# Feed-forward attention: zero fill of the padded query stack split by sequence, and diagonal tiles of the first head pair built on GpSimd

A Trainium2 kernel in raw Bass, reviewed for correctness before it was run.

## The reference

~~~python
import numpy as np
import jax
import jax.numpy as jnp
def _softmax(x, axis=-1):
    return jax.nn.softmax(x, axis=axis)
def _gelu(x):
    return jax.nn.gelu(x, approximate=True)
def _silu(x):
    return jax.nn.silu(x)
def _sigmoid(x):
    return jax.nn.sigmoid(x)
def _layernorm(x, axis=-1, eps=1e-05):
    m = jnp.mean(x, axis=axis, keepdims=True)
    v = jnp.var(x, axis=axis, keepdims=True)
    return (x - m) / jnp.sqrt(v + eps)
def _scatter_add(tgt, idx, src, axis=0):
    return tgt.at[idx].add(src)
def _segment_sum(src, seg, n):
    return jax.ops.segment_sum(src, seg, n)
kernel_name = 'mk_hybrid_d1_jaxref_r8_ef65d2'
def setup_inputs(seed: int=0):
    np.random.seed(seed)
    _w = jnp.asarray
    def _L0_attn_a_setup():
        import jax, jax.numpy as jnp
        import numpy as np
        EMBED_DIM = 128
        NUM_HEADS = 16
        HEAD_DIM = EMBED_DIM // NUM_HEADS
        SCALE = HEAD_DIM ** (-0.5)
        B, N = (2, 256)
        key = jax.random.key(seed)
        k1, k2, k3 = jax.random.split(key, 3)
        x = jax.random.normal(k1, (B, N, EMBED_DIM), dtype=jnp.float32)
        w_qkv = jax.random.normal(k2, (EMBED_DIM, 3 * EMBED_DIM), dtype=jnp.float32) * EMBED_DIM ** (-0.5)
        b_qkv = jnp.zeros((3 * EMBED_DIM,), dtype=jnp.float32)
        w_proj = jax.random.normal(k3, (EMBED_DIM, EMBED_DIM), dtype=jnp.float32) * EMBED_DIM ** (-0.5)
        b_proj = jnp.zeros((EMBED_DIM,), dtype=jnp.float32)
        return {'x': x, 'w_qkv': w_qkv, 'b_qkv': b_qkv, 'w_proj': w_proj, 'b_proj': b_proj}
    _L0_attn_a_in = _L0_attn_a_setup()
    def _L0_attn_b_setup():
        import jax, jax.numpy as jnp
        import numpy as np
        B, T, D, H, R = (4, 512, 128, 16, 32)
        DH = D // H
        key = jax.random.key(seed)
        ks = jax.random.split(key, 5)
        s = 0.02
        return {'x': jax.random.normal(ks[0], (B, T, D), dtype=jnp.float32), 'Wq': jax.random.normal(ks[1], (D, D), dtype=jnp.float32) * s, 'bq': jnp.zeros((D,), dtype=jnp.float32), 'Wd': jax.random.normal(ks[2], (D, R), dtype=jnp.float32) * s, 'bd': jnp.zeros((R,), dtype=jnp.float32), 'Wu': jax.random.normal(ks[3], (R, 2 * D), dtype=jnp.float32) * s, 'bu': jnp.zeros((2 * D,), dtype=jnp.float32), 'Wo': jax.random.normal(ks[4], (D, D), dtype=jnp.float32) * s, 'bo': jnp.zeros((D,), dtype=jnp.float32)}
    _L0_attn_b_in = _L0_attn_b_setup()
    def _L0_ffn_setup():
        import jax, jax.numpy as jnp
        import numpy as np
        DIM = 128
        DEPTH = 2
        HEADS = 8
        DIM_HEAD = 64
        WINDOW = 64
        INNER = HEADS * DIM_HEAD
        HID = int(DIM * 4 * 2 / 3)
        B, N = (2, 1024)
        QK_SCALE = 8.0
        def shift_token(t):
            t1, t2 = jnp.split(t, 2, axis=-1)
            t2 = jnp.pad(t2, ((0, 0), (1, 0), (0, 0)))[:, :-1]
            return jnp.concatenate([t1, t2], axis=-1)
        def l2norm(t):
            return t / jnp.clip(jnp.linalg.norm(t, axis=-1, keepdims=True), 1e-12)
        def rotate_half(x):
            x1, x2 = jnp.split(x, 2, axis=-1)
            return jnp.concatenate([-x2, x1], axis=-1)
        def rotary_xpos(q, k):
            n = q.shape[-2]
            half_idx = jnp.arange(0, DIM_HEAD, 2, dtype=jnp.float32)
            inv_freq = 1.0 / 10000.0 ** (half_idx / DIM_HEAD)
            t = jnp.arange(n, dtype=jnp.float32)
            freqs = t[:, None] * inv_freq[None, :]
            freqs = jnp.concatenate([freqs, freqs], axis=-1)
            base = (half_idx + 0.4 * DIM_HEAD) / (1.4 * DIM_HEAD)
            power = (t - n // 2) / float(WINDOW // 2)
            scale = base[None, :] ** power[:, None]
            scale = jnp.concatenate([scale, scale], axis=-1)
            cos, sin = (jnp.cos(freqs), jnp.sin(freqs))
            q = q * cos * scale + rotate_half(q) * sin * scale
            k = k * cos / scale + rotate_half(k) * sin / scale
            return (q, k)
        def local_attention(q, k, v):
            b, h, n, d = q.shape
            w = n // WINDOW
            bq = q.reshape(b, h, w, WINDOW, d) * QK_SCALE
            bk = k.reshape(b, h, w, WINDOW, d)
            bv = v.reshape(b, h, w, WINDOW, d)
            def look_around(t):
                p = jnp.pad(t, ((0, 0), (0, 0), (1, 0), (0, 0), (0, 0)))
                return jnp.concatenate([p[:, :, :w], p[:, :, 1:]], axis=3)
            bk, bv = (look_around(bk), look_around(bv))
            bt = jnp.arange(n).reshape(w, WINDOW)
            btp = jnp.pad(bt, ((1, 0), (0, 0)), constant_values=-1)
            btk = jnp.concatenate([btp[:w], btp[1:]], axis=1)
            sim = jnp.einsum('bhwid,bhwjd->bhwij', bq, bk)
            i = bt[:, :, None]
            j = btk[:, None, :]
            mask = (i < j) | (i > j + WINDOW) | (j == -1)
            sim = jnp.where(mask, -jnp.finfo(sim.dtype).max, sim)
            attn = jax.nn.softmax(sim, axis=-1)
            out = jnp.einsum('bhwij,bhwjd->bhwid', attn, bv)
            return out.reshape(b, h, n, d)
        def _layer(x, wqkv, qs, ksc, wo, lg, lb, w1, b1, w2, b2):
            b, n, _ = x.shape
            h = shift_token(x)
            qkv = h @ wqkv
            q, k, v = jnp.split(qkv, 3, axis=-1)
            to_heads = lambda t: t.reshape(b, n, HEADS, DIM_HEAD).transpose(0, 2, 1, 3)
            q, k, v = (to_heads(q), to_heads(k), to_heads(v))
            q = l2norm(q) * qs
            k = l2norm(k) * ksc
            q, k = rotary_xpos(q, k)
            o = local_attention(q, k, v)
            o = o.transpose(0, 2, 1, 3).reshape(b, n, INNER)
            x = x + o @ wo
            h = shift_token(x)
            mu = h.mean(-1, keepdims=True)
            var = h.var(-1, keepdims=True)
            h = (h - mu) / jnp.sqrt(var + 1e-05) * lg + lb
            h = h @ w1 + b1
            a, g = jnp.split(h, 2, axis=-1)
            h = a * jax.nn.gelu(g, approximate=False)
            x = x + h @ w2 + b2
            return x
        key = jax.random.key(seed)
        ks = jax.random.split(key, 6)
        return {'x': jax.random.normal(ks[0], (B, N, DIM), jnp.float32), 'wqkv': jax.random.normal(ks[1], (DEPTH, DIM, 3 * INNER), jnp.float32) * 0.02, 'q_scale': jnp.ones((DEPTH, DIM_HEAD), jnp.float32), 'k_scale': jnp.ones((DEPTH, DIM_HEAD), jnp.float32), 'wo': jax.random.normal(ks[2], (DEPTH, INNER, DIM), jnp.float32) * 0.02, 'ln_g': jnp.ones((DEPTH, DIM), jnp.float32), 'ln_b': jnp.zeros((DEPTH, DIM), jnp.float32), 'w1': jax.random.normal(ks[3], (DEPTH, DIM, 2 * HID), jnp.float32) * 0.02, 'b1': jnp.zeros((DEPTH, 2 * HID), jnp.float32), 'w2': jax.random.normal(ks[4], (DEPTH, HID, DIM), jnp.float32) * 0.02, 'b2': jnp.zeros((DEPTH, DIM), jnp.float32)}
    _L0_ffn_in = _L0_ffn_setup()
    _d = {'L0_attn_a_x': _L0_attn_a_in['x'], 'L0_attn_a_w_qkv': _L0_attn_a_in['w_qkv'], 'L0_attn_a_b_qkv': _L0_attn_a_in['b_qkv'], 'L0_attn_a_w_proj': _L0_attn_a_in['w_proj'], 'L0_attn_a_b_proj': _L0_attn_a_in['b_proj'], 'L0_attn_b_Wq': _L0_attn_b_in['Wq'], 'L0_attn_b_bq': _L0_attn_b_in['bq'], 'L0_attn_b_Wd': _L0_attn_b_in['Wd'], 'L0_attn_b_bd': _L0_attn_b_in['bd'], 'L0_attn_b_Wu': _L0_attn_b_in['Wu'], 'L0_attn_b_bu': _L0_attn_b_in['bu'], 'L0_attn_b_Wo': _L0_attn_b_in['Wo'], 'L0_attn_b_bo': _L0_attn_b_in['bo'], 'L0_ffn_wqkv': _L0_ffn_in['wqkv'], 'L0_ffn_q_scale': _L0_ffn_in['q_scale'], 'L0_ffn_k_scale': _L0_ffn_in['k_scale'], 'L0_ffn_wo': _L0_ffn_in['wo'], 'L0_ffn_ln_g': _L0_ffn_in['ln_g'], 'L0_ffn_ln_b': _L0_ffn_in['ln_b'], 'L0_ffn_w1': _L0_ffn_in['w1'], 'L0_ffn_b1': _L0_ffn_in['b1'], 'L0_ffn_w2': _L0_ffn_in['w2'], 'L0_ffn_b2': _L0_ffn_in['b2']}
    _x0 = _d['L0_attn_a_x']
    _d['L0_attn_a_x'] = jax.random.normal(jax.random.fold_in(jax.random.key(seed), 1), (4, 512, 128), dtype=_x0.dtype)
    del _x0
    return _d
def reference(L0_attn_a_x, L0_attn_a_w_qkv, L0_attn_a_b_qkv, L0_attn_a_w_proj, L0_attn_a_b_proj, L0_attn_b_Wq, L0_attn_b_bq, L0_attn_b_Wd, L0_attn_b_bd, L0_attn_b_Wu, L0_attn_b_bu, L0_attn_b_Wo, L0_attn_b_bo, L0_ffn_wqkv, L0_ffn_q_scale, L0_ffn_k_scale, L0_ffn_wo, L0_ffn_ln_g, L0_ffn_ln_b, L0_ffn_w1, L0_ffn_b1, L0_ffn_w2, L0_ffn_b2):
    def _L0_attn_a_ref(x, w_qkv, b_qkv, w_proj, b_proj):
        import jax, jax.numpy as jnp
        import numpy as np
        EMBED_DIM = 128
        NUM_HEADS = 16
        HEAD_DIM = EMBED_DIM // NUM_HEADS
        SCALE = HEAD_DIM ** (-0.5)
        B, N = (2, 256)
        b, n, c = x.shape
        qkv = x @ w_qkv + b_qkv
        qkv = qkv.reshape(b, n, 3, NUM_HEADS, HEAD_DIM)
        qkv = jnp.transpose(qkv, (2, 0, 3, 1, 4))
        q, k, v = (qkv[0], qkv[1], qkv[2])
        attn = jnp.einsum('bhnd,bhmd->bhnm', q, k) * SCALE
        attn = jax.nn.softmax(attn, axis=-1)
        out = jnp.einsum('bhnm,bhmd->bhnd', attn, v)
        out = jnp.transpose(out, (0, 2, 1, 3)).reshape(b, n, c)
        return out @ w_proj + b_proj
    def _L0_attn_b_ref(x, Wq, bq, Wd, bd, Wu, bu, Wo, bo):
        import jax, jax.numpy as jnp
        import numpy as np
        B, T, D, H, R = (4, 512, 128, 16, 32)
        DH = D // H
        b, t = (x.shape[0], x.shape[1])
        q = (x @ Wq + bq).reshape(b, t, H, DH)
        kv = ((x @ Wd + bd) @ Wu + bu).reshape(b, t, H, 2 * DH)
        k, v = (kv[..., :DH], kv[..., DH:])
        q = jax.nn.elu(q) + 1.0
        k = jax.nn.elu(k) + 1.0
        context = jnp.einsum('bthd,bthe->bhde', k, v)
        out = jnp.einsum('bthd,bhde->bthe', q, context)
        k_sum = k.sum(axis=1)
        z = 1.0 / (jnp.einsum('bthd,bhd->bth', q, k_sum) + 1e-06)
        out = out * z[..., None]
        return out.reshape(b, t, D) @ Wo + bo
    def _L0_ffn_ref(x, wqkv, q_scale, k_scale, wo, ln_g, ln_b, w1, b1, w2, b2):
        import jax, jax.numpy as jnp
        import numpy as np
        DIM = 128
        DEPTH = 2
        HEADS = 8
        DIM_HEAD = 64
        WINDOW = 64
        INNER = HEADS * DIM_HEAD
        HID = int(DIM * 4 * 2 / 3)
        B, N = (2, 1024)
        QK_SCALE = 8.0
        def shift_token(t):
            t1, t2 = jnp.split(t, 2, axis=-1)
            t2 = jnp.pad(t2, ((0, 0), (1, 0), (0, 0)))[:, :-1]
            return jnp.concatenate([t1, t2], axis=-1)
        def l2norm(t):
            return t / jnp.clip(jnp.linalg.norm(t, axis=-1, keepdims=True), 1e-12)
        def rotate_half(x):
            x1, x2 = jnp.split(x, 2, axis=-1)
            return jnp.concatenate([-x2, x1], axis=-1)
        def rotary_xpos(q, k):
            n = q.shape[-2]
            half_idx = jnp.arange(0, DIM_HEAD, 2, dtype=jnp.float32)
            inv_freq = 1.0 / 10000.0 ** (half_idx / DIM_HEAD)
            t = jnp.arange(n, dtype=jnp.float32)
            freqs = t[:, None] * inv_freq[None, :]
            freqs = jnp.concatenate([freqs, freqs], axis=-1)
            base = (half_idx + 0.4 * DIM_HEAD) / (1.4 * DIM_HEAD)
            power = (t - n // 2) / float(WINDOW // 2)
            scale = base[None, :] ** power[:, None]
            scale = jnp.concatenate([scale, scale], axis=-1)
            cos, sin = (jnp.cos(freqs), jnp.sin(freqs))
            q = q * cos * scale + rotate_half(q) * sin * scale
            k = k * cos / scale + rotate_half(k) * sin / scale
            return (q, k)
        def local_attention(q, k, v):
            b, h, n, d = q.shape
            w = n // WINDOW
            bq = q.reshape(b, h, w, WINDOW, d) * QK_SCALE
            bk = k.reshape(b, h, w, WINDOW, d)
            bv = v.reshape(b, h, w, WINDOW, d)
            def look_around(t):
                p = jnp.pad(t, ((0, 0), (0, 0), (1, 0), (0, 0), (0, 0)))
                return jnp.concatenate([p[:, :, :w], p[:, :, 1:]], axis=3)
            bk, bv = (look_around(bk), look_around(bv))
            bt = jnp.arange(n).reshape(w, WINDOW)
            btp = jnp.pad(bt, ((1, 0), (0, 0)), constant_values=-1)
            btk = jnp.concatenate([btp[:w], btp[1:]], axis=1)
            sim = jnp.einsum('bhwid,bhwjd->bhwij', bq, bk)
            i = bt[:, :, None]
            j = btk[:, None, :]
            mask = (i < j) | (i > j + WINDOW) | (j == -1)
            sim = jnp.where(mask, -jnp.finfo(sim.dtype).max, sim)
            attn = jax.nn.softmax(sim, axis=-1)
            out = jnp.einsum('bhwij,bhwjd->bhwid', attn, bv)
            return out.reshape(b, h, n, d)
        def _layer(x, wqkv, qs, ksc, wo, lg, lb, w1, b1, w2, b2):
            b, n, _ = x.shape
            h = shift_token(x)
            qkv = h @ wqkv
            q, k, v = jnp.split(qkv, 3, axis=-1)
            to_heads = lambda t: t.reshape(b, n, HEADS, DIM_HEAD).transpose(0, 2, 1, 3)
            q, k, v = (to_heads(q), to_heads(k), to_heads(v))
            q = l2norm(q) * qs
            k = l2norm(k) * ksc
            q, k = rotary_xpos(q, k)
            o = local_attention(q, k, v)
            o = o.transpose(0, 2, 1, 3).reshape(b, n, INNER)
            x = x + o @ wo
            h = shift_token(x)
            mu = h.mean(-1, keepdims=True)
            var = h.var(-1, keepdims=True)
            h = (h - mu) / jnp.sqrt(var + 1e-05) * lg + lb
            h = h @ w1 + b1
            a, g = jnp.split(h, 2, axis=-1)
            h = a * jax.nn.gelu(g, approximate=False)
            x = x + h @ w2 + b2
            return x
        for l in range(DEPTH):
            x = _layer(x, wqkv[l], q_scale[l], k_scale[l], wo[l], ln_g[l], ln_b[l], w1[l], b1[l], w2[l], b2[l])
        return x
    x = L0_attn_a_x
    x = x + _L0_attn_a_ref(_layernorm(x, axis=-1), L0_attn_a_w_qkv, L0_attn_a_b_qkv, L0_attn_a_w_proj, L0_attn_a_b_proj)
    x = x + _L0_ffn_ref(_layernorm(x, axis=-1), L0_ffn_wqkv, L0_ffn_q_scale, L0_ffn_k_scale, L0_ffn_wo, L0_ffn_ln_g, L0_ffn_ln_b, L0_ffn_w1, L0_ffn_b1, L0_ffn_w2, L0_ffn_b2)
    x = x + _L0_attn_b_ref(_layernorm(x, axis=-1), L0_attn_b_Wq, L0_attn_b_bq, L0_attn_b_Wd, L0_attn_b_bd, L0_attn_b_Wu, L0_attn_b_bu, L0_attn_b_Wo, L0_attn_b_bo)
    x = x + _L0_ffn_ref(_layernorm(x, axis=-1), L0_ffn_wqkv, L0_ffn_q_scale, L0_ffn_k_scale, L0_ffn_wo, L0_ffn_ln_g, L0_ffn_ln_b, L0_ffn_w1, L0_ffn_b1, L0_ffn_w2, L0_ffn_b2)
    return x
_drawn_inputs = setup_inputs
def setup_inputs(seed=0):
    import zlib
    import numpy as np
    out = dict(_drawn_inputs(seed))
    spreads = {'L0_attn_a_b_qkv': (0.0, 0.1),
     'L0_attn_a_b_proj': (0.0, 0.1),
     'L0_attn_b_bq': (0.0, 2.0),
     'L0_attn_b_bd': (0.0, 0.8),
     'L0_attn_b_bu': (0.0, 0.714),
     'L0_attn_b_bo': (0.0, 0.355),
     'L0_ffn_q_scale': (1.0, 0.6),
     'L0_ffn_k_scale': (1.0, 0.6),
     'L0_ffn_ln_g': (1.0, 0.6),
     'L0_ffn_ln_b': (0.0, 0.8),
     'L0_ffn_b1': (0.0, 0.8),
     'L0_ffn_b2': (0.0, 0.1)}
    factors = {'L0_attn_b_Wq': 26.051,
     'L0_attn_b_Wd': 8.0,
     'L0_attn_b_Wu': 8.0,
     'L0_attn_b_Wo': 5.178,
     'L0_ffn_w1': 3.74,
     'L0_ffn_w2': 3.676}
    for name, (base, spread) in spreads.items():
        noise = np.random.default_rng([zlib.crc32(name.encode()), seed]).standard_normal(out[name].shape)
        drawn = base * np.exp(spread * noise) if base else spread * noise
        out[name] = jnp.asarray(drawn.astype(out[name].dtype))
    for name, factor in factors.items():
        out[name] = (out[name] * factor).astype(out[name].dtype)
    return out
~~~

## The kernel before

This version passed the check below.

Parts that the change does not touch are left out, as marked.

~~~python
from contextlib import ExitStack
import numpy as np
import concourse.bass as bass
from concourse import mybir
F32 = mybir.dt.float32
F32R = mybir.dt.float32r
BF16 = mybir.dt.bfloat16
ACT = mybir.ActivationFunctionType
ALU = mybir.AluOpType
AX_X = mybir.AxisListType.X
P = 128
T = 512
NB = 2
BANKS = 8
HA, DA = 16, 8
RUNS = [(0, 2), (0, 1), (0, 0), (1, 2), (2, 2)]
SLOTS = 9
ROWS = 2
VCOLS = 12
GUARD_ROW = SLOTS * DA
LAG = 3
HW, DW, WIN = 8, 64, 64
PAIRS = HW // 2
SPAN = P + WIN
HID = 341
HID_BLOCKS = [(0, 128), (128, 128), (256, HID - 256)]
MASKED = -1e30
LN_EPS = 1e-5
EXP_AND_LN, SQRT, GELU = "natural_log_exp_and_others", "sqrt_and_others", "gelu_and_others"
_WIDTHS = [("ident", P), ("center", P), ("mean", 1), ("cosq", T), ("sinq", T), ("cosk", T), ("sink", T),
           ("head_sum", 64), ("block8", P + HA), ("ones", P)]
CONST = {}
# ... lines 33 to 36 left out
CONST_COLS = _at
CONSTB = {"ident": (0, P), "minus1": (P, 2 * P), "mask_first": (2 * P, 2 * P + SPAN),
          "mask_q": (2 * P + SPAN, 2 * P + 2 * SPAN), "mask_k": (2 * P + 2 * SPAN, 2 * P + 3 * SPAN)}
CONSTB_COLS = 2 * P + 3 * SPAN
SPREAD_COLS = 8 * P
# ... lines 42 to 80 left out
class Phase:
    def __init__(self, nc, label):
        self.nc, self.label, self.held, self.ctx = nc, label, {}, ExitStack()
    def __call__(self, name):
        if name not in self.held:
            self.held[name] = self.ctx.enter_context(self.nc.semaphore(f"{self.label}_{name}"))
# ... lines 87 to 96 left out
def build(nc, a, out):
    x_d = a["L0_attn_a_x"]
    B = x_d.shape[0]
    with ExitStack() as top:
        def sb(name, shape, dt=F32, ctx=top):
            return ctx.enter_context(nc.sbuf_tensor(name, shape, dt))
        psum = top.enter_context(nc.psum_tensor("psum", [P, BANKS, T], F32))
# ... lines 104 to 106 left out
        X = sb("X", [P, NB, T])
        Y = sb("Y", [P, NB, T])
        HH = sb("HH", [P, NB, T], F32R)
        HL = sb("HL", [P, NB, T], F32R)
# ... lines 111 to 182 left out
        parts_d = nc.dram_tensor("parts", [NB, 2, HA, 3, DA, T], BF16).ap()
        minus_ones = nc.dram_tensor("minus_ones", [1, HA, T], BF16).ap()
        s = Phase(nc, "load")
        casting = ExitStack()
        constb_f = casting.enter_context(nc.sbuf_tensor("constb_f", [P, CONSTB_COLS + SPREAD_COLS], F32))
        minus = casting.enter_context(nc.sbuf_tensor("minus", [HA, T], BF16))
        zero = casting.enter_context(nc.sbuf_tensor("zero", [P, 1], F32))
        block = nc.Block()
        with block:
            @block.vector
            def _(dve):
                nc.vector.memset(minus[:, :], -1.0).then_inc(s("minus"), 1)
                nc.vector.memset(zero[:, :], 0.0).then_inc(s("zero"), 1)
                dve.wait_ge(s("zero"), 1)
                for part in (HH, HL):
                    for n in range(NB):
                        nc.vector.tensor_copy(part[64:P, n, 0:1], zero[64:P, :]).then_inc(s("first_tokens"), 1)
                dve.wait_ge(s("tables"), 16)
                nc.vector.tensor_copy(constb[:, :], constb_f[:, 0:CONSTB_COLS]).then_inc(s("tables_cast"), 1)
# ... lines 202 to 218 left out
            @block.gpsimd
            def _(pool):
                nc.gpsimd.memset(eps[:, :], LN_EPS).then_inc(s("eps"), 1)
                pool.wait_ge(s("eps"), 1)
        s.close()
        casting.close()
# ... lines 225 to 242 left out
SHIFTED = [(slice(0, 64), slice(0, T), slice(0, T)), (slice(64, P), slice(1, T), slice(0, T - 1))]
# ... lines 244 to 254 left out
def attention_a(nc, a, g, pair):
    psum, X, Y, cst, ident = g.psum, g.X, g.Y, g.cst, g.ident
    wa, wpa, bqk, bpa, x_d, parts_d = g.wa, g.wpa, g.bqk, g.bpa, g.x_d, g.parts_d
    with ExitStack() as ctx:
        def sb(name, shape, dt=F32):
            return ctx.enter_context(nc.sbuf_tensor(name, shape, dt))
        QS = sb("QS", [P, NB, HA, T], BF16)
        KS = sb("KS", [P, NB, HA, T], BF16)
        VA = sb("VA", [P, NB, 4, HA, VCOLS])
        OC = sb("OC", [P, NB, 4, T])
        STACKING = 16 * (2 * len(RUNS) + 1)
# ... lines 266 to 275 left out
        with ExitStack() as prep:
            def sp_(name, shape, dt=F32):
                return prep.enter_context(nc.sbuf_tensor(name, shape, dt))
            XT = sp_("XT", [P, NB, 4, P])
            XC = sp_("XC", [P, NB, T])
            bufs = ln_buffers(sp_)
            QF = sp_("QF", [P, NB, 2, T])
            PRT = sp_("PRT", [P, NB, 2, 3, T], BF16)
# ... lines 284 to 287 left out
            with block:
# ... lines 289 to 297 left out
                @block.gpsimd
                def _(pool):
                    for i, stack in enumerate((QS, KS)):
                        rows = stack[64:P, :, :, :].rearrange("p n h t -> p (n h t)").bitcast(F32)
                        nc.gpsimd.memset(rows, 0.0).then_inc(s("stacks_zero"), 1)
                        pool.wait_ge(s("stacks_zero"), i + 1)
                    for n in range(NB):
                        nc.gpsimd.memset(VA[:, n, :, :, :], 0.0).then_inc(s("v_zero"), 1)
                        pool.wait_ge(s("v_zero"), n + 1)
                    for n in range(NB):
                        nc.gpsimd.memset(VA[:, n, :, :, DA:DA + 1], 1.0).then_inc(s("v_ones"), 1)
                    pool.wait_ge(s("v_ones"), NB)
                @block.tensor
                def _(pe):
# ... lines 312 to 367 left out
        with ExitStack() as main:
            def sm(name, shape, dt=F32):
                return main.enter_context(nc.sbuf_tensor(name, shape, dt))
            PT = sm("PT", [P, 8, 4, T])
            M = sm("M", [P, 4, 2, 4])
            MROW = sm("MROW", [2, ROWS, T], BF16)
            s = next_s
            UNITS = NB * HA // 2
            SLOT = [(2, 3), (4, 5)]
            O_BANK = 6
            TURN_AFTER = 2
# ... lines 379 to 391 left out
            with block:
                @block.tensor
                def _(pe):
                    def take(*use):
# ... lines 396 to 398 left out
                        return bank(*use)
                    def scores(unit, k):
                        n, h = where(unit)
                        if h == 0 and k == 0:
# ... lines 403 to 487 left out
                def _(act):
# ... lines 489 to 501 left out
                    for u in range(UNITS):
                        for half in range(4):
                            head = 2 * u + half // 2
                            if head >= 8 and head % 4 == 0 and half % 2 == 0:
                                act.wait_ge(s("summed"), head // 4 - 1)
                            i = 4 * u + half
                            act.wait_ge(s("scored_by_key"), i + 1)
# ... lines 509 to 517 left out
        with ExitStack() as tail:
            def st(name, shape, dt=F32):
                return tail.enter_context(nc.sbuf_tensor(name, shape, dt))
            raw = st("raw", [P, 3 * T])
            RD = st("RD", [P, NB, 4, HA])
            OT = st("OT", [P, NB, 4, HA, DA])
            ON = st("ON", [P, NB, T])
# ... lines 525 to 527 left out
            with block:
# ... lines 529 to 531 left out
                @block.gpsimd
                def _(pool):
                    for i in range(3):
                        cols = slice(T * i, T * i + T)
                        pool.wait_ge(s("weights_high"), i + 1)
                        nc.gpsimd.tensor_tensor(g.wqkv_l[:, cols], raw[:, cols], g.wqkv_h[:, cols].bitcast(F32),
                                                ALU.subtract).then_inc(s("weights_low"), 1)
                    pool.wait_ge(s("weights_low"), 3)
                @block.tensor
                def _(pe):
# ... lines 542 to 629 left out
    for n in range(NB):
        dve.wait_ge(s(tag + "ln_sd"), n + 1)
        nc.vector.reciprocal(b["recip"][:, n, :], b["recip"][:, n, :]).then_inc(s(tag + "ln_recip"), 1)
        dve.wait_ge(s(tag + "ln_recip"), n + 1)
        diagonals(nc, g, b["diag"][:, n, :, :], b["recip"][:, n, :]).then_inc(s(tag + "ln_diag"), 1)
    for n in range(NB):
        dve.wait_ge(s(tag + "ln_kept"), n + 1)
        dve.wait_ge(s(tag + "ln_spread"), n + 1)
        nc.vector.tensor_tensor(dst[:, n, :], b["centered"][:, n, :], psum[:, 4 * n + 1, :], ALU.mult)\
          .then_inc(s(tag + "y_new"), 1)
def feed_forward_schedule():
    def each(stage, n, items):
        return [(stage, n, i) for i in items]
    plan = each("project", 0, range(2 * PAIRS)) + [("shift", 1), ("value", 0, 0), ("ssq", 0)]
    plan += each("value", 0, (1, 2, 3)) + [("rotate", 0, 0), ("norm", 0), ("rotate", 0, 1)]
    plan += each("project", 1, range(5)) + [("spread", 0, 0), ("cast", 0, 0), ("spread", 0, 1), ("rotate", 0, 2)]
    plan += each("project", 1, (5, 6)) + [("scores", 0), ("cast", 0, 1), ("rotate", 0, 3), ("spread", 0, 2)]
    plan += [("scores", 1), ("cast", 0, 2), ("rotate", 1, 0), ("project", 1, 7), ("by_key", 0), ("spread", 0, 3)]
    plan += [("scores", 2), ("cast", 0, 3), ("by_key", 1), ("rotate", 1, 1), ("ssq", 1), ("sums", 0), ("divide", 0)]
    plan += [("scores", 3), ("norm", 1), ("value", 1, 0), ("value", 1, 1), ("rotate", 1, 2), ("by_key", 2),
             ("sums", 1), ("divide", 1)]
    plan += each("value", 1, (2, 3)) + [("spread", 1, 0), ("cast", 1, 0), ("by_key", 3), ("rotate", 1, 3),
                                        ("spread", 1, 1), ("cast", 1, 1), ("scores", 4), ("sums", 2), ("divide", 2)]
    plan += [("scores", 5), ("spread", 1, 2), ("cast", 1, 2), ("split", 0), ("by_key", 4), ("sums", 3), ("divide", 3)]
    plan += [("scores", 6), ("spread", 1, 3), ("cast", 1, 3), ("by_key", 5), ("split", 1), ("wo", 0), ("sums", 4),
             ("divide", 4)]
    plan += [("scores", 7), ("center", 0), ("by_key", 6), ("split", 2), ("sums", 5), ("var", 0), ("divide", 5)]
    plan += [("by_key", 7), ("deviation", 0), ("sums", 6), ("divide", 6), ("sums", 7), ("divide", 7)]
    plan += each("w1", 0, (0, 1)) + [("wo", 1), ("w1", 0, 2), ("center", 1), ("w2", 0), ("var", 1), ("deviation", 1),
                                  ("next_shift", 0)]
    plan += each("w1", 1, range(3)) + [("w2", 1)]
    return plan
def feed_forward(nc, g, layer, call):
    psum, Y, eps, cst, cstb = g.psum, g.Y, g.eps, g.cst, g.cstb
    HH, HL, wqkv_h, wqkv_l = g.HH, g.HL, g.wqkv_h, g.wqkv_l
    wo, w1, w2, b1, vecs, qks = g.wo, g.w1, g.w2, g.b1, g.vecs, g.qks
    BLOCKS = 2 * PAIRS
    SWAPS = 4
    CASTS = 4
    plan = feed_forward_schedule()
    order = []
    for stage, *i in plan:
        if stage == "project":
            order += [("project", *i)]
        elif stage == "ssq":
            order += [("ssq", i[0])]
        elif stage in ("value", "wo", "center", "var", "deviation", "w2"):
            order += [(stage, *i)]
        elif stage == "spread":
            order += [("spread", i[0], 2 * i[1] + w) for w in range(2)]
        elif stage in ("scores", "by_key"):
            order += [(stage, *i, j, half) for j in range(2) for half in range(2)]
        elif stage == "sums":
            order += [("den", *i), ("num", *i)]
        elif stage == "w1":
# ... lines 685 to 688 left out
    def last_read(use):
# ... lines 690 to 694 left out
        if kind == "spread":
            return "qk_ready", BLOCKS * i[0] + i[1] + 1
        if kind in ("scores", "by_key"):
            return "maxed" if kind == "scores" else "exped", 4 * i[0] + 2 * i[1] + i[2] + 1
        if kind in ("gate", "up"):
            return "hidden", 3 * i[0] + i[1] + 1
        return {"ssq": "sd", "den": "den_refined", "num": "o_ready", "wo": "y_mid", "center": "ln_kept",
                "var": "ln_sd", "deviation": "ln_scaled", "w2": "y_new"}[kind], i[0] + 1
    with ExitStack() as ctx:
        def sb(name, shape, dt=F32):
            return ctx.enter_context(nc.sbuf_tensor(f"f{call}_{name}", shape, dt))
        QK = sb("QK", [P, NB, PAIRS, 2, T])
        SINK = sb("SINK", [P, T])
        SWAP = sb("SWAP", [P, SWAPS, 2, T])
        QZ = sb("QZ", [P, NB, HW, T])
        QB = sb("QB", [P, CASTS, 2, T], BF16)
        KB = sb("KB", [P, CASTS, WIN + T], BF16)
        V = sb("V", [P, NB, 4, T])
        SQ = sb("SQ", [P, BLOCKS, T])
        R = sb("R", [P, T])
        RH = sb("RH", [P, T], F32R)
        RL = sb("RL", [P, T], F32R)
        PT = sb("PT", [P, 4, 4 * SPAN])
        M = sb("M", [P, 4, 4])
        D = sb("D", [P, 4, 4, P], BF16)
        LR = sb("LR", [P, NB, 4])
        RD = sb("RD", [P, 2, T])
# ... lines 722 to 732 left out
        s = Phase(nc, f"f{call}")
        def put_on_diagonals(ops, engine, head):
            engine.wait_ge(s("maxed"), 2 * head + 2)
            if head >= 4:
                engine.wait_ge(s("by_key"), 2 * (head - 4) + 2)
            ops.tensor_tensor(D[:, head % 4, :, :], cstb("ident")[:, None, :].to_broadcast([P, 4, P]),
                              M[:, head % 4, :, None].to_broadcast([P, 4, P]), ALU.mult).then_inc(s("diag"), 1)
        block = nc.Block()
        with block:
            @block.sync
            def _(sp):
                for stage, *i in plan:
                    if stage == "project" and i[1] % 2:
                        pair = PAIRS * i[0] + i[1] // 2
                        sp.wait_ge(s("projected"), 2 * pair + 2)
                        if pair >= SWAPS:
                            sp.wait_ge(s("rotation_added"), 2 * (pair - SWAPS) + 2)
                        for row in range(0, P, 32):
                            sp.dma_start(SWAP[row:row + 32, pair % SWAPS, :, :],
                                         QK[row ^ 32:(row ^ 32) + 32, i[0], i[1] // 2, :, :])\
                              .then_inc(s(f"swapped{pair % SWAPS}"), 16)
                    elif stage == "ssq" and i == [0]:
                        loads = g.load_layer(sp, layer, s("weights"))
                        assert loads == g.LATE_WEIGHTS
                    elif stage == "ssq" and i == [1]:
                        sp.wait_ge(s("ssq"), 2)
                        sp.dma_start(raw, g.wqkv_of(1 - layer)).then_inc(s("raw"), 16)
                sp.wait_ge(s("rotated"), BLOCKS * NB)
                sp.wait_ge(s("k_table"), 1)
                pieces = g.attention_scales(1 - layer)
                for dst, src in pieces:
                    sp.dma_start(dst, src).then_inc(s("next_layer"), 16)
                sp.wait_ge(s("next_layer"), 16 * len(pieces))
            @block.gpsimd
            def _(pool):
                for n in range(NB):
                    for j in range(2):
                        other = slice(DW * (1 - j), DW * (1 - j) + DW)
                        nc.gpsimd.memset(QZ[other, n, j:HW:2, :], 0.0).then_inc(s("zeroed"), 1)
                        pool.wait_ge(s("zeroed"), 2 * n + j + 1)
                nc.gpsimd.memset(KB[:, :, 0:WIN], 0.0).then_inc(s("zeroed"), 1)
                pool.wait_ge(s("zeroed"), 2 * NB + 1)
                for stage, *i in plan:
                    if stage == "rotate":
                        n, c = i
                        pair = PAIRS * n + c
                        for w in range(2):
                            if w == 1:
                                pool.wait_ge(s("k_table"), 1)
                                pool.wait_ge(s(f"swapped{pair % SWAPS}"), 64 * (pair // SWAPS + 1))
                                nc.gpsimd.tensor_tensor(SWAP[:, pair % SWAPS, 1, :], SWAP[:, pair % SWAPS, 1, :],
                                                        SINK[:, :], ALU.mult).then_inc(s("k_rotated"), 1)
                                pool.wait_ge(s("k_rotated"), pair + 1)
                            pool.wait_ge(s("rotated"), 2 * pair + w + 1)
                            nc.gpsimd.tensor_tensor(QK[:, n, c, w, :], QK[:, n, c, w, :],
                                                    SWAP[:, pair % SWAPS, w, :], ALU.add)\
                              .then_inc(s("rotation_added"), 1)
                    elif stage == "shift":
                        shift_low(nc, nc.gpsimd, s, g, 1, "start_", True)
                    elif stage == "split":
                        cols = slice(T * i[0], T * i[0] + T)
                        pool.wait_ge(s("weights_high"), i[0] + 1)
                        nc.gpsimd.tensor_tensor(wqkv_l[:, cols], raw[:, cols], wqkv_h[:, cols].bitcast(F32),
                                                ALU.subtract).then_inc(s("weights_low"), 1)
                    elif stage == "scores" and i[0]:
                        for j in range(2):
                            put_on_diagonals(nc.gpsimd, pool, 2 * i[0] + j)
            @block.tensor
            def _(pe):
                def take(*use):
                    i = at[use]
                    if i >= BANKS:
                        name, value = last_read(order[i - BANKS])
                        pe.wait_ge(s(name), value)
                    return psum[:, i % BANKS, :]
                def project(n, b):
                    col = P * (PAIRS * (b % 2) + b // 2)
                    if n and b == 0:
                        pe.wait_ge(s("start_shifted"), 2)
                    dst = take("project", n, b)
                    nc.tensor.matmul(dst, wqkv_h[:, col:col + P], HH[:, n, :], start=True, stop=False)
                    nc.tensor.matmul(dst, wqkv_h[:, col:col + P], HL[:, n, :], start=False, stop=False)
                    nc.tensor.matmul(dst, wqkv_l[:, col:col + P], HH[:, n, :], start=False, stop=True)\
                      .then_inc(s("project"), 1)
                def ssq(n):
                    dst = take("ssq", n)
                    pe.wait_ge(s("squares_of_second" if n else "squares_of_first"), BLOCKS)
                    for w in range(2):
                        for c in range(PAIRS):
                            last = nc.tensor.matmul(dst[32 * c:32 * c + 32, :], cst("head_sum", 32 * w, 32),
                                                    SQ[:, 2 * c + w, :], start=(w == 0), stop=(w == 1))
                    last.then_inc(s("ssq"), 1)
                def value(n, t):
                    dst, cols = take("value", n, t), slice(P * t, P * t + P)
# ... lines 827 to 830 left out
                def spread(n, c):
                    pe.wait_ge(s("norm_split"), n + 1)
                    for w in range(2):
# ... lines 834 to 836 left out
                        nc.tensor.matmul(dst, rows, RL[:, :], start=False, stop=True).then_inc(s("spread"), 1)
                def scores(i):
                    n, c = i // PAIRS, i % PAIRS
                    pe.wait_ge(s("cast"), BLOCKS * n + 2 * c + 2)
                    for j in range(2):
                        for half in range(2):
                            dst = take("scores", i, j, half)
                            for k in range(2):
                                tile = 2 * half + k
# ... lines 846 to 848 left out
                                last = nc.tensor.matmul(part, cstb("ident"), cstb("mask_q" if tile else "mask_first"),
                                                        start=False, stop=True)
                            last.then_inc(s("scores"), 1)
                def by_key(i):
                    n, c = i // PAIRS, i % PAIRS
                    for j in range(2):
                        head = 2 * i + j
                        pe.wait_ge(s("diag"), head + 1)
                        for half in range(2):
                            dst = take("by_key", i, j, half)
                            for k in range(2):
                                tile = 2 * half + k
# ... lines 861 to 865 left out
                                nc.tensor.matmul(part, cstb("ident"), cstb("mask_k", 0, width),
                                                 start=False, stop=False)
                                diag = D[:, head % 4, :, :].rearrange("p a b -> p (a b)")
                                last = nc.tensor.matmul(part, cstb("minus1"), diag[:, P * tile:P * tile + width],
                                                        start=False, stop=True)
                            last.then_inc(s("by_key"), 1)
                def sums(i):
                    n, c = i // PAIRS, i % PAIRS
                    pe.wait_ge(s("exped"), 4 * i + 4)
                    for kind in ("den", "num"):
# ... lines 876 to 885 left out
                        last.then_inc(s(kind), 1)
                for stage, *i in plan:
                    if stage == "project":
                        project(*i)
                    elif stage == "ssq":
                        ssq(*i)
                    elif stage == "value":
                        value(*i)
                    elif stage == "spread":
                        spread(*i)
                    elif stage == "scores":
                        scores(*i)
                    elif stage == "by_key":
                        by_key(*i)
                    elif stage == "sums":
                        sums(*i)
                    elif stage == "wo":
                        n = i[0]
                        pe.wait_ge(s("weights"), g.LATE_WEIGHTS)
                        pe.wait_ge(s("o_ready"), PAIRS * (n + 1))
                        dst = take("wo", n)
                        for c in range(PAIRS):
                            last = nc.tensor.matmul(dst, wo[:, c, :], QK[:, n, c, 0, :], start=(c == 0),
                                                    stop=(c == PAIRS - 1))
                        last.then_inc(s("wo"), 1)
                    elif stage == "center":
# ... lines 912 to 940 left out
            def _(act):
                for stage, *i in plan:
                    if stage == "project":
                        n, b = i
                        c, w = b // 2, b % 2
                        act.wait_ge(s("project"), BLOCKS * n + b + 1)
                        nc.scalar.activation(QK[:, n, c, w, :], psum[:, bank("project", n, b), :], ACT.Copy)\
                          .then_inc(s("projected"), 1)
                        if n:
                            act.wait_ge(s("ssq"), 1)
                            nc.scalar.activation(SQ[:, b, :], psum[:, bank("project", n, b), :], ACT.Square)\
                              .then_inc(s("squares_of_second"), 1)
                    elif stage == "ssq":
                        n = i[0]
                        nc.scalar.preload_act_table_set(SQRT)
                        act.wait_ge(s("ssq"), n + 1)
                        if n:
                            act.wait_ge(s("norm_split"), n)
                        nc.scalar.activation(R[:, :], psum[:, bank("ssq", n), :], ACT.Sqrt).then_inc(s("sd"), 1)
                        nc.scalar.preload_act_table_set(EXP_AND_LN)
                    elif stage == "value":
# ... lines 962 to 965 left out
                    elif stage == "split":
# ... lines 967 to 969 left out
                        nc.scalar.activation(wqkv_h[:, cols], raw[:, cols], ACT.Copy).then_inc(s("weights_high"), 1)
                    elif stage == "cast":
                        n, c = i
                        pair = PAIRS * n + c
                        if pair >= CASTS:
                            act.wait_ge(s("scores"), 4 * (pair - CASTS) + 4)
                        act.wait_ge(s("qk_ready"), BLOCKS * n + 2 * c + 1)
                        nc.scalar.activation(QB[:, pair % CASTS, :, :], QZ[:, n, 2 * c:2 * c + 2, :], ACT.Copy)\
                          .then_inc(s("cast"), 1)
                        act.wait_ge(s("qk_ready"), BLOCKS * n + 2 * c + 2)
                        nc.scalar.activation(KB[:, pair % CASTS, WIN:WIN + T], QK[:, n, c, 1, :], ACT.Copy)\
                          .then_inc(s("cast"), 1)
                    elif stage == "by_key":
                        i = i[0]
                        for j in range(2):
                            if i >= 2:
                                act.wait_ge(s("num"), i - 1)
                            for half in range(2):
                                act.wait_ge(s("by_key"), 4 * i + 2 * j + half + 1)
                                width = SPAN + min(SPAN, T - P * (2 * half + 1))
                                nc.scalar.activation(
                                    PT[:, (2 * i + j) % 4, 2 * SPAN * half:2 * SPAN * half + width],
                                    psum[:, bank("by_key", i, j, half), 0:width], ACT.Exp, scale=8.0)\
                                  .then_inc(s("exped"), 1)
                    elif stage == "sums":
                        i = i[0]
                        act.wait_ge(s("den"), i + 1)
# ... lines 997 to 1015 left out
                    elif stage == "w1":
                        n, blk = i
                        w = HID_BLOCKS[blk][1]
                        if n == 0 and blk == 0:
                            nc.scalar.preload_act_table_set(GELU)
                        act.wait_ge(s("weights"), g.LATE_WEIGHTS)
# ... lines 1022 to 1025 left out
            def _(dve):
                def rotate(n, c):
                    pair = PAIRS * n + c
                    dve.wait_ge(s("projected"), 2 * pair + 2)
                    dve.wait_ge(s(f"swapped{pair % SWAPS}"), 64 * (pair // SWAPS + 1))
# ... lines 1031 to 1037 left out
                def norm(n):
                    dve.wait_ge(s("sd"), n + 1)
                    nc.vector.tensor_scalar(R[:, :], R[:, :], 1e-12, None, ALU.max).then_inc(s("clipped"), 1)
                    dve.wait_ge(s("clipped"), n + 1)
                    nc.vector.reciprocal(R[:, :], R[:, :]).then_inc(s("norm_recip"), 1)
                    dve.wait_ge(s("norm_recip"), n + 1)
                    if n:
                        dve.wait_ge(s("spread"), BLOCKS * n)
                    nc.vector.tensor_copy(RH[:, :], R[:, :]).then_inc(s("norm_high"), 1)
                    dve.wait_ge(s("norm_high"), n + 1)
                    nc.vector.tensor_tensor(RL[:, :], R[:, :], RH[:, :].bitcast(F32), ALU.subtract)\
                      .then_inc(s("norm_split"), 1)
                def normalise(n, c):
                    for w in range(2):
                        i = BLOCKS * n + 2 * c + w
                        dve.wait_ge(s("spread"), i + 1)
                        dve.wait_ge(s("rotation_added"), i + 1)
                        if i == 0:
                            dve.wait_ge(s("zeroed"), 2 * NB + 1)
                        r = psum[:, bank("spread", n, 2 * c + w), :]
                        if w == 0:
                            nc.vector.tensor_tensor(QZ[0:DW, n, 2 * c, :], QK[0:DW, n, c, 0, :], r[0:DW, :], ALU.mult)
                            nc.vector.tensor_tensor(QZ[DW:P, n, 2 * c + 1, :], QK[DW:P, n, c, 0, :], r[DW:P, :],
                                                    ALU.mult).then_inc(s("qk_ready"), 1)
                        else:
                            nc.vector.tensor_tensor(QK[:, n, c, 1, :], QK[:, n, c, 1, :], r, ALU.mult)\
                              .then_inc(s("qk_ready"), 1)
                def maxima(i):
                    for j in range(2):
                        head = 2 * i + j
                        if head >= 4:
                            dve.wait_ge(s("diag"), head - 3)
                        for half in range(2):
                            dve.wait_ge(s("scores"), 2 * head + half + 1)
                            nc.vector.tensor_reduce(
                                M[:, head % 4, 2 * half:2 * half + 2],
                                psum[:, bank("scores", i, j, half), 0:2 * SPAN].rearrange("p (k x) -> p k x", k=2),
                                AX_X, ALU.max).then_inc(s("maxed"), 1)
                def divide(i):
                    n, c = i // PAIRS, i % PAIRS
                    dve.wait_ge(s("den_recip"), i + 1)
                    nc.vector.tensor_tensor(QK[:, n, c, 0, :], psum[:, bank("den", i), :], RD[:, i % 2, :],
# ... lines 1080 to 1089 left out
                for stage, *i in plan:
                    if stage == "project" and i[0] == 0:
                        b = i[1]
                        dve.wait_ge(s("projected"), b + 1)
                        q = QK[:, 0, b // 2, b % 2, :]
                        nc.vector.tensor_tensor(SQ[:, b, :], q, q, ALU.mult).then_inc(s("squares_of_first"), 1)
                    elif stage == "shift":
                        shift_high(nc, s, g, 1, "start_")
                    elif stage == "next_shift":
                        dve.wait_ge(s("y_new"), 1)
                        shift_high(nc, s, g, 0)
                        shift_low(nc, nc.vector, s, g, 0)
                    elif stage == "rotate":
                        rotate(*i)
                    elif stage == "norm":
                        norm(*i)
                    elif stage == "spread":
                        normalise(*i)
                    elif stage == "scores":
                        maxima(*i)
                        if i[0] == 0:
                            for head in range(2):
                                put_on_diagonals(nc.vector, dve, head)
                    elif stage == "divide":
                        divide(*i)
                    elif stage == "wo":
                        n = i[0]
                        dve.wait_ge(s("wo"), n + 1)
                        nc.vector.tensor_tensor(Y[:, n, :], Y[:, n, :], psum[:, bank("wo", n), :], ALU.subtract)\
                          .then_inc(s("y_mid"), 1)
                        dve.wait_ge(s("y_mid"), n + 1)
                        nc.vector.tensor_copy(mid(n)[0:64, :], Y[0:64, n, :])
                        nc.vector.tensor_copy(mid(n)[64:P, 1:T], Y[64:P, n, 0:T - 1])
                        nc.vector.memset(mid(n)[64:P, 0:1], 0.0).then_inc(s("shifted_mid"), 1)
                    elif stage == "center":
                        n = i[0]
                        dve.wait_ge(s("ln_squared"), n + 1)
                        nc.vector.tensor_copy(centered(n), psum[:, bank("center", n), :]).then_inc(s("ln_kept"), 1)
                    elif stage == "var":
                        n = i[0]
                        dve.wait_ge(s("ln_sd"), n + 1)
# ... lines 1131 to 1161 left out
def attention_b(nc, g):
    psum, X, Y, cst, ident = g.psum, g.X, g.Y, g.cst, g.ident
    with ExitStack() as ctx:
        def sb(name, shape, dt=F32):
            return ctx.enter_context(nc.sbuf_tensor("b_" + name, shape, dt))
        first = ln_buffers(lambda name, *rest: sb("1" + name, *rest))
        second = ln_buffers(lambda name, *rest: sb("2" + name, *rest))
        Q = sb("Q", [P, NB, T])
        NEG = sb("NEG", [P, NB, T])
        E = sb("E", [P, NB, T])
        LAT = sb("LAT", [33, NB, T])
        KT = sb("KT", [P, NB, 4, P])
        NEGK = sb("NEGK", [P, NB, 4, P])
        EK = sb("EK", [P, NB, 4, P])
        VT = sb("VT", [P, NB, 4, P + HA])
        CTX = sb("CTX", [P, NB, P + HA])
        DEN = sb("DEN", [P, NB, 4, HA])
        OT = sb("OT", [P, NB, 4, HA, DA])
        ON = sb("ON", [P, NB, T])
# ... lines 1181 to 1184 left out
        with block:
            @block.gpsimd
            def _(pool):
                for n in range(NB):
                    nc.gpsimd.memset(LAT[32:33, n, :], 1.0).then_inc(s("ones"), 1)
                    pool.wait_ge(s("ones"), 2 * n + 1)
                    nc.gpsimd.memset(VT[:, n, :, P:P + HA], 1.0).then_inc(s("ones"), 1)
                    pool.wait_ge(s("ones"), 2 * n + 2)
            @block.tensor
            def _(pe):
# ... lines 1195 to 1314 left out
def store(nc, g, out, pair):
    psum, X, Y = g.psum, g.X, g.Y
    with ExitStack() as ctx:
        OUT = ctx.enter_context(nc.sbuf_tensor("OUT", [P, NB, 4, P], F32))
# ... lines 1319 to 1346 left out
def kernel(**inputs):
# ... lines 1348 to 1354 left out
    args = {name: nc.dram_tensor(name + "_dram", a.shape, mybir.dt.from_np(a.dtype), kind="ExternalInput").ap()
            for name, a in arrays.items()}
    shape = inputs["L0_attn_a_x"].shape
    out = nc.dram_tensor("out_dram", shape, F32, kind="ExternalOutput").ap()
# ... lines 1359 to 1362 left out
~~~

## The change

The change shortens the work at the head of the feed-forward phase. GpSimd now clears only the first sequence's half of `QZ` and the pad columns of `KB` up front. The second sequence's half is cleared at a new schedule entry `("zero", 1)`, well before it is first read. The diagonal tiles `D` for heads 0 and 1, which VectorE used to build, move to GpSimd like those of all other heads, which takes two instructions off the busier VectorE stream.

~~~diff
--- before.py
+++ after.py
@@ -644,9 +644,9 @@
     plan += each("value", 0, (1, 2, 3)) + [("rotate", 0, 0), ("norm", 0), ("rotate", 0, 1)]
     plan += each("project", 1, range(5)) + [("spread", 0, 0), ("cast", 0, 0), ("spread", 0, 1), ("rotate", 0, 2)]
     plan += each("project", 1, (5, 6)) + [("scores", 0), ("cast", 0, 1), ("rotate", 0, 3), ("spread", 0, 2)]
     plan += [("scores", 1), ("cast", 0, 2), ("rotate", 1, 0), ("project", 1, 7), ("by_key", 0), ("spread", 0, 3)]
-    plan += [("scores", 2), ("cast", 0, 3), ("by_key", 1), ("rotate", 1, 1), ("ssq", 1), ("sums", 0), ("divide", 0)]
+    plan += [("scores", 2), ("cast", 0, 3), ("by_key", 1), ("rotate", 1, 1), ("ssq", 1), ("zero", 1), ("sums", 0), ("divide", 0)]
     plan += [("scores", 3), ("norm", 1), ("value", 1, 0), ("value", 1, 1), ("rotate", 1, 2), ("by_key", 2),
              ("sums", 1), ("divide", 1)]
     plan += each("value", 1, (2, 3)) + [("spread", 1, 0), ("cast", 1, 0), ("by_key", 3), ("rotate", 1, 3),
                                         ("spread", 1, 1), ("cast", 1, 1), ("scores", 4), ("sums", 2), ("divide", 2)]
@@ -764,15 +764,16 @@
                     sp.dma_start(dst, src).then_inc(s("next_layer"), 16)
                 sp.wait_ge(s("next_layer"), 16 * len(pieces))
             @block.gpsimd
             def _(pool):
-                for n in range(NB):
+                def zero(n):
                     for j in range(2):
                         other = slice(DW * (1 - j), DW * (1 - j) + DW)
                         nc.gpsimd.memset(QZ[other, n, j:HW:2, :], 0.0).then_inc(s("zeroed"), 1)
-                        pool.wait_ge(s("zeroed"), 2 * n + j + 1)
+                        pool.wait_ge(s("zeroed"), 2 * n + j + 1 + (n > 0))
+                zero(0)
                 nc.gpsimd.memset(KB[:, :, 0:WIN], 0.0).then_inc(s("zeroed"), 1)
-                pool.wait_ge(s("zeroed"), 2 * NB + 1)
+                pool.wait_ge(s("zeroed"), 3)
                 for stage, *i in plan:
                     if stage == "rotate":
                         n, c = i
                         pair = PAIRS * n + c
@@ -788,14 +789,17 @@
                                                     SWAP[:, pair % SWAPS, w, :], ALU.add)\
                               .then_inc(s("rotation_added"), 1)
                     elif stage == "shift":
                         shift_low(nc, nc.gpsimd, s, g, 1, "start_", True)
+                    elif stage == "zero":
+                        pool.wait_ge(s("rotation_added"), 2 * (PAIRS + 1) + 2)
+                        zero(1)
                     elif stage == "split":
                         cols = slice(T * i[0], T * i[0] + T)
                         pool.wait_ge(s("weights_high"), i[0] + 1)
                         nc.gpsimd.tensor_tensor(wqkv_l[:, cols], raw[:, cols], wqkv_h[:, cols].bitcast(F32),
                                                 ALU.subtract).then_inc(s("weights_low"), 1)
-                    elif stage == "scores" and i[0]:
+                    elif stage == "scores":
                         for j in range(2):
                             put_on_diagonals(nc.gpsimd, pool, 2 * i[0] + j)
             @block.tensor
             def _(pe):
@@ -1052,9 +1056,11 @@
                         i = BLOCKS * n + 2 * c + w
                         dve.wait_ge(s("spread"), i + 1)
                         dve.wait_ge(s("rotation_added"), i + 1)
                         if i == 0:
-                            dve.wait_ge(s("zeroed"), 2 * NB + 1)
+                            dve.wait_ge(s("zeroed"), 3)
+                        if i == BLOCKS:
+                            dve.wait_ge(s("zeroed"), 5)
                         r = psum[:, bank("spread", n, 2 * c + w), :]
                         if w == 0:
                             nc.vector.tensor_tensor(QZ[0:DW, n, 2 * c, :], QK[0:DW, n, c, 0, :], r[0:DW, :], ALU.mult)
                             nc.vector.tensor_tensor(QZ[DW:P, n, 2 * c + 1, :], QK[DW:P, n, c, 0, :], r[DW:P, :],
@@ -1106,11 +1112,8 @@
                     elif stage == "spread":
                         normalise(*i)
                     elif stage == "scores":
                         maxima(*i)
-                        if i[0] == 0:
-                            for head in range(2):
-                                put_on_diagonals(nc.vector, dve, head)
                     elif stage == "divide":
                         divide(*i)
                     elif stage == "wo":
                         n = i[0]
~~~

## The check

The check is the build for the chip, then a run in the instruction-level simulator with its race detector on. The run must end, and the outputs must be finite and agree with the reference within bounds. The ways it can end:

A. it passes
B. a data race: two accesses to the same memory (SBUF, PSUM or DRAM) that nothing orders, a PSUM bank conflict among them
C. a semaphore race: a wait that different increments can meet, or an increment or clear that is not ordered with a wait and can change what the wait sees
D. deadlock or hang: instructions wait on each other for ever, whether the build finds the cycle, the simulator stops, or the run times out
E. NaN or inf turns up in an output or on the way
F. wrong values: finite, but they differ from the reference by more than the check allows
G. a read of memory that was never written or still holds another tile's data, or an access out of bounds
H. the build refuses the kernel: no space, an operand or instruction that the hardware rules do not allow, or a check of the builder such as low-precision accumulation
I. the chip stops the program with an error

## The review, before the run

**1. Counts on `zeroed`.** Only GpSimd increments it.
- `zero(0)` gives 1 and 2, with waits for 1 and 2.
- The `KB` memset gives 3, with a wait for 3.
- `zero(1)` waits for `2 * n + j + 1 + (n > 0)`, which is 4 and then 5, against increments 4 and 5.
- VectorE waits for 3 at `i == 0` and for 5 at `i == BLOCKS` (8). Every increment is waited for before the next is issued, so each value has one meaning.

**2. Zero halves of `QZ[:, 1]`.**
- The ninth `qk_ready` comes from `normalise(1, 0)`, w=0. That is the iteration that waits for `zeroed` 5, so memset, VectorE and ScalarE form a chain.
- `("spread", 1, 0)` is the first n=1 spread in the plan and follows `("zero", 1)`. No read can see unwritten bytes.
- The memset covers 64:128 of even heads and 0:64 of odd heads. VectorE writes the opposite halves, so they do not overlap.
- A hidden alias of `QZ[:, 1]` live before the new zero stage is unlikely: the old code needed those zeros to survive from the start to the n=1 casts.

**3. `KB` pad.** PE reads it in `scores`, behind `cast`, then `qk_ready`, then VectorE's wait for 3. The `KB` memset is increment 3, so this is covered.

**4. The wait before `zero(1)`.** `2 * (PAIRS + 1) + 2` is 12. GpSimd has by then passed rotate (0,0) to (0,3), (1,0) and (1,1): six pairs with two increments each, exactly 12, all its own. It cannot block.

**5. `diag`, `D` and `M`.**
- All 16 increments now come from GpSimd in head order. PE waits for `head + 1`.
- `M[:, 0]` is rewritten at head 4 behind `diag` ≥ 1, which now means GpSimd has finished reading it.
- `D[:, 0]` is rewritten at head 4 behind `by_key` ≥ 2.
- VectorE loses its self-waits on `maxed` 2 and 4. Heads 2 and 3 never had them, and PE recycles score banks on `maxed` itself. PE still learns of VectorE's maxima through GpSimd's wait on `maxed`.

**6. Deadlock. This is the place that deserves least trust**, because GpSimd now blocks at `("scores", 0)` before rotate (0,3).
- It needs `maxed` 2 and 4, so VectorE `maxima(0)`, PE `scores(0)`, and cast (0,0).
- Before that stage VectorE runs `normalise` (0,0) and (0,1), which need `rotation_added` up to 4. GpSimd has already done rotate (0,0), (0,1) and (0,2), giving 6.
- PE's preceding projections (1,5) and (1,6) need bank recycling and `start_shifted`, whose GpSimd part sits earlier in the plan.
- On the sync queue, the swap for project (1,5) waits for `rotation_added` 6, already met. The one waiting for 8 belongs to project (1,7), later in the plan.
- The waits visible here point to the same stage or an earlier one, so plan order is a valid order and no cycle forms.

**7. The new stage in the other loops.** `("zero", 1)` matches no branch of the visible `order` builder or engine loops. Stages such as `rotate`, `cast` and `divide` already fall through in several of them, so a catch-all branch in the omitted lines is implausible. Bank numbers are unchanged because `zero` adds nothing to `order`.

**8. Build and numerics.** The memset shapes are unchanged. The GpSimd `tensor_tensor` into bf16 `D` was already used for heads 2 to 15, and all its operands are in SBUF. The same values are computed.

Chances: A 93%, B 2%, C 1%, D 2%, E 0.5%, F 0.5%, G 0.5%, H 0.4%, I 0.1%.

Forecast: A.

## The result

The version passed the check.

## An earlier try

An earlier version of this change failed with a data race:

~~~text
RaceCondition: Serialization hazard (Pool instruction with Q7 core 4 writing SBUF partitions 64-79 then Pool instruction with Q7 core 0 writing SBUF partitions 64-79): the earlier instruction is Pool instruction #44 and engine Pool is only synchronized with Pool instructions through #43 when the current instruction issues; two Q7 cores both reading, or both writing, the same 16 SBUF partitions at the same time can corrupt data and hang the Pool engine (seen on trn2 hardware). Make the Pool engine wait for the earlier instruction's completion before it issues the current one.
Earlier instruction:
I-2019 :  PL TensorTensor wait:S[f0_rotated]>=12 out=[dt.float32@f0_QK_set+5632:[[8192, 128], [1, 512]]] in=[dt.float32@f0_QK_set+5632:[[8192, 128], [1, 512]], dt.float32@f0_SWAP_set+1536:[[4096, 128], [1, 512]]] op=AluOpType.add  update:S[f0_rotation_added]++1
Current instruction:
I-2020 :  PL Memset out=[dt.float32@f0_QZ_set+528384:[[8192, 64], [1024, 4], [1, 512]]] mode=Const constant=0  update:S[f0_zeroed]++1
~~~

From that version to this one:

~~~diff
--- before.py
+++ after.py
@@ -785,18 +785,19 @@
                                                         SINK[:, :], ALU.mult).then_inc(s("k_rotated"), 1)
                                 pool.wait_ge(s("k_rotated"), pair + 1)
                             pool.wait_ge(s("rotated"), 2 * pair + w + 1)
                             nc.gpsimd.tensor_tensor(QK[:, n, c, w, :], QK[:, n, c, w, :],
                                                     SWAP[:, pair % SWAPS, w, :], ALU.add)\
                               .then_inc(s("rotation_added"), 1)
                     elif stage == "shift":
                         shift_low(nc, nc.gpsimd, s, g, 1, "start_", True)
                     elif stage == "zero":
+                        pool.wait_ge(s("rotation_added"), 2 * (PAIRS + 1) + 2)
                         zero(1)
                     elif stage == "split":
                         cols = slice(T * i[0], T * i[0] + T)
                         pool.wait_ge(s("weights_high"), i[0] + 1)
                         nc.gpsimd.tensor_tensor(wqkv_l[:, cols], raw[:, cols], wqkv_h[:, cols].bitcast(F32),
                                                 ALU.subtract).then_inc(s("weights_low"), 1)
                     elif stage == "scores":
                         for j in range(2):
                             put_on_diagonals(nc.gpsimd, pool, 2 * i[0] + j)
~~~

## Which parts matter

Each of these was run through the same check:

- the change without its part at lines 772 to 774 (from `pool.wait_ge(s("zeroed"), 2 * n + j + 1)`) of the kernel before: deadlocked ("DeadlockException: Deadlock detected! / simulate(): machine quiescent with 17 timeline(s) still parked — deadlock: /   core 0 I-1889: parked on SemWait { wait: SyncWait { sync_type: semaphore, id: 168, ant_name: Some("f0_projected"), wait_mode: sem_ge_imm, wait_value: Some(10), wait_reg: None }, receive_overhead_ns: 0 }")
- the change without its part at lines 792 to 792 (from `elif stage == "split":`) of the kernel before: deadlocked ("DeadlockException: Deadlock detected! / simulate(): machine quiescent with 10 timeline(s) still parked — deadlock: /   core 0 I-1923: parked on SemWait { wait: SyncWait { sync_type: semaphore, id: 177, ant_name: Some("f0_rotated"), wait_mode: sem_ge_imm, wait_value: Some(16), wait_reg: None }, receive_overhead_ns: 0 }")
- the change without its part at lines 1056 to 1112 (from `dve.wait_ge(s("zeroed"), 2 * NB + 1)`) of the kernel before: deadlocked ("DeadlockException: Deadlock detected! / simulate(): machine quiescent with 20 timeline(s) still parked — deadlock: /   core 0 I-1901: parked on SemWait { wait: SyncWait { sync_type: semaphore, id: 168, ant_name: Some("f0_projected"), wait_mode: sem_ge_imm, wait_value: Some(14), wait_reg: None }, receive_overhead_ns: 0 }")

## Why

**The wait ahead of `zero(1)` carries the pass.** The earlier try lacked `pool.wait_ge(s("rotation_added"), 2 * (PAIRS + 1) + 2)` and failed.

- The earlier instruction waited for `f0_rotated` 12. `2 * pair + w + 1` equals 12 at pair 5, w = 1, so it is the last add of `("rotate", 1, 1)`. Its offset 5632 is 4096 + 1024 + 512, which is `QK[:, 1, 1, 1, :]`.
- The current instruction is the j = 0 memset of `zero(1)`. Offset 528384 is 64 × 8192 + 4096, which is partition 64 of `QZ[:, 1]`.

The two share no byte. The clash is over partitions. The add covers 128 partitions, and core 4 has 64-79. The memset starts at partition 64, and the message gives 64-79 to core 0.

The Trainium skill's page "GPSIMD Engine Reference" says that consecutive Pool instructions are no barrier between Q7 cores. "Only synchronized … through #43" fits the `k_rotated` wait that follows the multiply just before the add.

The added wait asks for 12. Six pairs have passed by then, with two increments each, so it orders exactly that add and GpSimd itself has already issued all 12.

**After `zero(1)`.** The inner waits are 4 and 5, so both memsets have finished before GpSimd goes on to the 128-partition work of `("scores", 3)`. Without `+ (n > 0)` each wait would lag one increment; whether the check would object was not run.

**The split of `zeroed` into 3 and 5.** Three runs show that its parts belong together.

- *Without lines 772 to 774.* `zero(0)` is not called, the `KB` memset brings the count to 1, and GpSimd then waits for 5 before its plan loop. `zero(1)` lies behind that wait. The printed `f0_projected` 10 fits the sync stream's pair 4 (2 × 4 + 2). PE's `project(1, 0)` needs `start_shifted` 2; that presumably comes from GpSimd's `shift` branch, which calls `shift_low`, whose body is left out.
- *Without the `zero` branch.* The count stays at 3. VectorE waits for 5 in `("spread", 1, 0)`, which precedes `("rotate", 1, 3)` in the plan. The printed `f0_rotated` 16 fits the sync stream's closing `sp.wait_ge(s("rotated"), BLOCKS * NB)`.
- *Without lines 1056 to 1112.* VectorE waits for 5 already in `("spread", 0, 0)`. GpSimd stops ahead of `("zero", 1)`: its `("rotate", 0, 2)` waits for `rotated` 5, and VectorE comes to its own `("rotate", 0, 2)`, whose increments lie in lines left out, only after that spread. ScalarE stops in cast (0,0) on `qk_ready` 1, with `projected` at 8 + 5 = 13. The printed wait for 14 fits the swap of `project(1, 5)`.

In the full change VectorE waits for 3 at `i == 0`, which GpSimd reaches before its plan, and for 5 at `i == BLOCKS`, a stage after `("zero", 1)`.

**The data itself.** ScalarE's cast of `QZ[:, 1]` waits for `qk_ready` 9. VectorE gives that only after its wait for `zeroed` 5, so the cast never sees unwritten halves.

**`D` for heads 0 and 1.** GpSimd waits for `maxed` 2 and 4 before building them. Heads 4 and 5 reuse the slots behind `by_key` 2 and 4. All `diag` increments now come from one engine in head order.

**What the runs leave open.** No run isolates the move of the diagonals: the third run gives VectorE its building of them back, together with the old `zeroed` wait, but leaves GpSimd's in place, and stops before either is reached. The parked instructions are matched to streams by their wait values, since the messages name no engine.

## On a chip

The pass shows ordering and values, not whether time was saved. The Trainium skill's page "SBUF — State Buffer" says that a GpSimd instruction that reads SBUF contends with a VectorE instruction that has two SBUF inputs, so the gain from moving work to GpSimd is open. The Pool hazard itself matters on hardware: the tool message says it was seen on trn2.

## The review in hindsight

The forecast was right. The deciding steps were section 1, the count of `zeroed` against waits 3 and 5, and section 6, which put GpSimd's block at `("scores", 0)` into plan order. The runs with parts left out bear on section 1: each deadlocks over the count of `zeroed`.

There is one real flaw. Section 4 treats the wait ahead of `zero(1)` only as a possible block ("It cannot block") and never asks what it orders. The earlier try shows that the pass rests on it: without it, the last `rotation_added` add and the first memset meet on partitions 64-79 from different Q7 cores. Section 2 compared only bytes of `QZ`, and section 6 named deadlock as the place that deserves least trust. The memset's start at partition 64, directly behind a 128-partition GpSimd instruction, was there to read in `other = slice(DW * (1 - j), DW * (1 - j) + DW)`.

## What to carry to other kernels

When a GpSimd instruction moves to a new place in its stream, check its start partition against the Pool instructions before and after it that no wait on completion separates from it. The order of the stream does not hold the Q7 cores apart, and two instructions with no byte in common can still clash over 16 partitions; a wait on the earlier one's completion is what the tool message asks for. When one count is split into stages, change the producer's waits, the late producer and every consumer's threshold together: each piece left out here ended in a deadlock.
